# A change to a kernel

A Trainium2 kernel in Tile. Each change is traced through the code before it is run; then its result is given, and at the end why.

## The inputs

From the reference program:

~~~python
kernel_name = 'mk_conv_attn_hybrid_d4_conv_nchw128_9806b4'
~~~

The reference program's inputs, by name, type and shape:

~~~text
x: float32 [4, 128, 64, 64]
L0_conv_w_value: float32 [128, 128]
L0_conv_b_value: float32 [128]
L0_conv_w_off: float32 [128, 256]
L0_conv_b_off: float32 [256]
L0_conv_w_out: float32 [128, 128]
L0_conv_b_out: float32 [128]
L0_conv_bn_gamma: float32 [128]
L0_conv_bn_beta: float32 [128]
L0_conv_bn_mean: float32 [128]
L0_conv_bn_var: float32 [128]
L1_conv_lin1_w: float32 [128, 128]
L1_conv_lin1_b: float32 [128]
L1_conv_dw_w: float32 [128, 1, 3, 3]
L1_conv_dw_b: float32 [128]
L1_conv_fc_in_w: float32 [128, 32]
L1_conv_mam_in_w: float32 [2, 32, 257]
L1_conv_mam_conv_w: float32 [2, 192, 4]
L1_conv_mam_conv_b: float32 [2, 192]
L1_conv_mam_dt_bias: float32 [2, 1]
L1_conv_mam_A_log: float32 [2, 1]
L1_conv_mam_D: float32 [2, 1]
L1_conv_mam_norm_w: float32 [2, 64]
L1_conv_mam_out_w: float32 [2, 64, 32]
L1_conv_fc_out_w: float32 [32, 128]
L1_conv_bn_g: float32 [128]
L1_conv_bn_b: float32 [128]
L1_conv_conv4_w: float32 [128, 128]
L1_conv_conv4_b: float32 [128]
L2_attn_theta_attn: float32 [8]
L2_attn_phi_ffn: float32 [8]
L2_attn_w1: float32 [2048, 8]
L2_attn_b1: float32 [2048]
L2_attn_w2: float32 [128, 2048]
L2_attn_b2: float32 [128]
L2_attn_gamma1: float32 [128]
L2_attn_beta1: float32 [128]
L2_attn_gamma2: float32 [128]
L2_attn_beta2: float32 [128]
L2_ffn_router_w: float32 [128, 8]
L2_ffn_router_b: float32 [8]
L2_ffn_expert_w: float32 [8, 128, 128]
L2_ffn_expert_b: float32 [8, 128]
L3_attn_W1: float32 [256, 16]
L3_attn_b1: float32 [16]
L3_attn_w2: float32 [16, 1]
L3_attn_b2: float32 [1]
L3_ffn_router_w: float32 [128, 8]
L3_ffn_router_b: float32 [8]
L3_ffn_expert_w: float32 [8, 128, 128]
L3_ffn_expert_b: float32 [8, 128]
~~~

## The kernel

This version passes the check below. Parts that the changes do not touch are left out, as marked.

~~~python
from contextlib import ExitStack
import concourse.bass as bass
import concourse.tile as tile
from concourse import mybir
from concourse.masks import make_identity
from concourse._compat import with_exitstack
F32 = mybir.dt.float32
I32 = mybir.dt.int32
AF = mybir.ActivationFunctionType
ALU = mybir.AluOpType
AX = mybir.AxisListType
PSUM = bass.MemoryType.PSUM
DRAM = bass.MemoryType.DRAM
P = 128
NB = 4
HW = 64
L = HW * HW
NT = L // P
WP = HW + 2
NQ = 4352
PADC = WP * (WP + 1)
G, KP, CG = 8, 9, 16
GK = G * KP
NE = 8
FF = 2048
NFC = FF // P
DI = 64
MAGIC = 12582912.0
TWO_PI_HI = 6.28125
TWO_PI_LO = 0.0019353071795864769
INV_TWO_PI = 0.15915494309189535
HALF_PI = 1.5707963267948966
COLS = [
    ("bn0_g", 1), ("bn0_b", 1), ("bn0_m", 1), ("bn0_v", 1), ("b_out", 1),
    ("lin1_b", 1), ("dw_w", 9), ("dw_b", 1), ("bn_g", 1), ("bn_b", 1),
    ("conv4_b", 1), ("norm_w", 1), ("cb_B", 1), ("cb_C", 1),
    ("ffn_b1", NFC), ("ffn_b2", 1), ("att_b1", 1),
]
ROWS = [
    ("b_value", P), ("b_off", G * 27), ("tm_bias", 2 * 192), ("dt_bias", 2),
    ("A_log", 2), ("D", 2), ("theta", 8), ("phi", 8), ("gamma1", P),
    ("beta1", P), ("gamma2", P), ("beta2", P), ("router_b2", NE),
    ("router_b3", NE), ("att_b2", 1),
]
def _places(fields):
    at, out = 0, {}
    for name, n in fields:
        out[name] = slice(at, at + n)
        at += n
# ... lines 50 to 55 stand in the diff
            self.tc, self.engine = tc, engine
        def __getattr__(self, name):
# ... lines 58 to 64 stand in the diff
        self.tc, self.nc, self.ins, self.out = tc, tc.nc, ins, out
        nc = self.nc
        self.const = ctx.enter_context(tc.tile_pool(name="const", bufs=1))
        self.X = self.const.tile([P, NB * L], F32, name="X")
        self.cols = self.const.tile([P, NCOLS], F32, name="cols")
        self.rows = self.const.tile([P, NROWS], F32, name="rows")
        nc.scalar.dma_start(self.cols, ins["cols"])
        nc.scalar.dma_start(self.rows, ins["rows"].partition_broadcast(P))
        self.ident = self.const.tile([P, P], F32, name="ident")
        make_identity(nc, self.ident)
        self.ones = self.const.tile([P, P], F32, name="ones")
        nc.vector.memset(self.ones, 1.0)
        self.eps5 = self.const.tile([P, 1], F32, name="eps5")
        nc.vector.memset(self.eps5, 1e-5)
        self.halfpi = self.const.tile([P, 1], F32, name="halfpi")
        nc.vector.memset(self.halfpi, HALF_PI)
    def col(self, name):
        return self.cols[:, COL[name]]
    def row(self, name):
        return self.rows[:, ROW[name]]
    def load(self, pool, name, shape, view=None, eng=None):
        t = pool.tile(shape, F32, name=f"w_{name}")
        (eng or self.nc.scalar).dma_start(t, self.ins[name] if view is None else view)
        return t
    def layer0(self):
        tc, nc, X = self.tc, self.nc, self.X
        R, R2 = 1, 2
        W, W2 = 2 * R + 3, 2 * R2 + 3
        E = R2 + 1
        NR = HW // 2
        TG = 4
        NQS = NR // TG
        NO = 27
        M = TG * G
        TW = HW + 2 * E
        NWO = P + NO * G
        with ExitStack() as outer:
            fp = outer.enter_context(tc.tile_pool(name="d0x", bufs=1))
            over = fp.tile([1, 1], I32, name="over")
            with ExitStack() as ctx:
                cp = ctx.enter_context(tc.tile_pool(name="d0c", bufs=1))
                sm = ctx.enter_context(tc.tile_pool(name="d0s", bufs=3))
                vp = ctx.enter_context(tc.tile_pool(name="d0v", bufs=1))
                wp = ctx.enter_context(tc.tile_pool(name="d0w", bufs=1))
                qp = ctx.enter_context(tc.tile_pool(name="d0q", bufs=2))
                dram = ctx.enter_context(tc.tile_pool(name="d0d", bufs=1, space=DRAM))
                pa = ctx.enter_context(tc.tile_pool(name="d0pa", bufs=2, space=PSUM))
                pp = ctx.enter_context(tc.tile_pool(name="d0pp", bufs=2, space=PSUM))
                pt = ctx.enter_context(tc.tile_pool(name="d0pt", bufs=2, space=PSUM))
                pc = ctx.enter_context(tc.tile_pool(name="d0pc", bufs=1, space=PSUM))
                pr_ = ctx.enter_context(tc.tile_pool(name="d0pr", bufs=1, space=PSUM))
                for n in range(NB):
                    for h in range(2):
                        s = slice(n * L + h * L // 2, n * L + (h + 1) * L // 2)
                        nc.sync.dma_start(X[:, s], self.ins["x"][n][:, h * L // 2:(h + 1) * L // 2])
# ... lines 120 to 127 left out
                nc.vector.tensor_copy(brow[:, 0:P], self.row("b_value"))
                for dst, src, st in ((w, w_off, 32), (brow, self.row("b_off"), 27)):
                    d5 = dst[:, P:].rearrange("p (a x y g) -> p a x y g", a=3, x=3, y=3)
                    s3 = src.rearrange("p (g j) -> p j g", j=st)
                    for a in range(3):
                        for kx in range(3):
                            j0, step = (2 * kx + a, 6) if a < 2 else (18 + kx, 3)
                            nc.vector.tensor_copy(d5[:, a, kx], s3[:, j0:j0 + 2 * step + 1:step, :])
# ... lines 136 to 191 left out
                def statistics(n, nc):
# ... lines 193 to 199 left out
                    pg = pp.tile([P, 512], F32, name="pg", tag="pp")
# ... lines 201 to 207 left out
                    pg2 = pp.tile([P, 512], F32, name="pg2", tag="pp")
# ... lines 209 to 217 left out
                    pb = pp.tile([P, 512], F32, name="pb", tag="pp")
# ... lines 219 to 224 left out
                for _ in statistics(0, nc):
# ... lines 226 to 232 left out
                def columns(n, q):
                    return slice(n * NR + TG * q, n * NR + TG * (q + 1))
                def tents(om, m, r):
                    D = 2 * r + 1
# ... lines 237 to 239 left out
                    for d in range(-r, r + 1):
                        if abs(d) == r:
                            k = R2 + r - 1
                            nc.scalar.activation(tent[:, d + r, :], o, AF.Relu, bias=shift[:, k:k + 1],
                                                 scale=float(d // r))
                        else:
                            nc.scalar.activation(ab, o, AF.Abs, bias=shift[:, d + R2:d + R2 + 1])
                            nc.scalar.activation(tent[:, d + r, :], ab, AF.Relu, bias=self.ones[:, 0:1],
                                                 scale=-1.0)
                    return tent
                def weights(om, tent, wt, m, r):
                    D = 2 * r + 1
                    N = 2 * r + 3
# ... lines 253 to 256 left out
                    Q = wp.tile([P, D, N, C], F32, name=f"Q{r}", tag="Q")
# ... lines 258 to 265 left out
                    product(Q[:, :, D:N, :], 2, D - 2, D)
# ... lines 267 to 291 left out
                def project(a, k):
# ... lines 293 to 298 left out
                    ps = pp.tile([P, 512], F32, name="psp", tag="pp")
# ... lines 300 to 358 left out
                def exceptions(n):
# ... lines 360 to 377 left out
                    for _ in weights(ocf, tents(ocf, G, R2), wt, G, R2):
# ... lines 379 to 412 left out
                products, wts, read = {}, {}, {}
# ... lines 414 to 417 left out
                def multiply(i, s):
# ... lines 419 to 424 left out
                    products[s] = pr
# ... lines 426 to 428 left out
                def accumulate(i, s):
                    if s == 0:
                        sums[i] = pa.tile([P, TG * P], F32, name="acc")
                    for u in range(W):
                        nc.tensor.matmul(sums[i], self.ident, products[s][:, u, :],
                                         start=(s == 0 and u == 0), stop=(s == W - 1 and u == W - 1))
                def cast(i):
                    at_ = wp.tile([P, TG * P], F32, name="at_")
                    for k in range(TG):
                        ks = slice(k * P, (k + 1) * P)
                        nc.scalar.activation(at_[:, ks], sums[i][:, ks], AF.Copy,
                                             scale=fine[:, i * TG + k:i * TG + k + 1])
# ... lines 441 to 455 left out
                def finish(i, oT):
# ... lines 457 to 460 left out
                    nc.scalar.activation(sl, pO, AF.Silu, bias=bbi, scale=bsc)
                    return sl
                def settle(i, sl):
# ... lines 464 to 472 left out
                before = []
                for r in range(-4, LAST_R + 1):
# ... lines 475 to 499 left out
                    def gathering():
                        for a in before:
                            rank(a)
                        for a in before:
# ... lines 504 to 506 left out
                    for k in range(W):
# ... lines 508 to 522 left out
                        if stat is not None:
                            next(stat, None)
                        if r > 0:
                            if k == 0:
                                for a in before:
# ... lines 528 to 530 left out
                                held = None
                            if k == 2:
                                ohc = [onehot(*which(a), "ohc") for a in before]
                            if k == W - 1:
                                for a, oh in zip(before, ohc):
                                    collect(a, oh)
                        if k == 1:
                            if at_ is not None:
                                turn(r - 1, at_)
                        if r > 0:
                            if held is not None:
                                settle(held[0], finish(*held))
                                held = None
                            if k > 0 and left:
                                i, oh = left.pop(0)
                                held = i, spread(i, oh)
                        if k == TG - 1 and nxt is not None and nxt < NB * NQS:
# ... lines 548 to 555 left out
                        if extra is not None:
                            next(extra, None)
                    before = ahead
# ... lines 559 to 567 left out
                pm = pp.tile([P, 512], F32, name="pm", tag="pp")
# ... lines 569 to 575 left out
    def layer0_gather(self):
        tc, nc, X = self.tc, self.nc, self.X
        for n in range(NB):
            for h in range(2):
                s = slice(n * L + h * L // 2, n * L + (h + 1) * L // 2)
                nc.sync.dma_start(X[:, s], self.ins["x"][n][:, h * L // 2:(h + 1) * L // 2])
        with ExitStack() as ctx:
            cp = ctx.enter_context(tc.tile_pool(name="l0c", bufs=1))
            sm = ctx.enter_context(tc.tile_pool(name="l0s", bufs=2))
# ... lines 585 to 595 left out
            b_off = self.row("b_off")
# ... lines 597 to 622 left out
            for h in range(2):
                hs = slice(64 * h, 64 * h + 64)
                nc.gpsimd.iota(bi[hs].rearrange("p (a b) -> p a b", b=3), pattern=[[0, 3], [1, 3]],
                               base=-1, channel_multiplier=1)
                nc.gpsimd.iota(byi[hs].rearrange("p t (a b) -> p t a b", b=3),
# ... lines 628 to 637 left out
            TQ = 4
            N = TQ * GK
            for n in range(NB):
# ... lines 641 to 668 left out
                for b in range(NQ // P):
                    ps = pt.tile([P, 4, P], F32, name="ps", tag="pt")
                    for k, off in enumerate((0, 1, WP, WP + 1)):
                        s = b * P + off
                        nc.tensor.matmul(ps[:, k, :], XP[:, s:s + P], w_value, start=True, stop=False)
                        nc.tensor.matmul(ps[:, k, :], valid_at(s), self.row("b_value")[0:1, :],
# ... lines 675 to 683 left out
                for q in range(NT // TQ):
# ... lines 685 to 697 left out
                    sxy = ip.tile([P, 2, N], F32, name="sxy")
# ... lines 699 to 706 left out
                    fi = ip.tile([P, 2, N], I32, name="fi")
                    fl = ip.tile([P, 2, N], F32, name="fl")
                    up = ip.tile([P, 2, N], F32, name="up")
# ... lines 710 to 718 left out
                    idx = ip.tile([P, N], I32, name="idx", bufs=2)
# ... lines 720 to 722 left out
                    w4 = ip.tile([P, N, 4], F32, name="w4", bufs=2)
# ... lines 724 to 732 left out
                    for h in range(TQ // 4):
# ... lines 734 to 755 left out
                        nc.scalar.activation(sl, pO, AF.Silu, bias=bbi, scale=bsc)
# ... lines 757 to 759 left out
    def layer1(self):
# ... lines 761 to 763 left out
        NG = 8
        GS = NT // NG
        with ExitStack() as ctx:
# ... lines 767 to 772 left out
            pp = ctx.enter_context(tc.tile_pool(name="l1pp", bufs=1, space=PSUM))
# ... lines 774 to 783 left out
            for t, name in ((taps, "taps4"), (out_wT, "out_wT"), (fc_out, "fc_out")):
                nc.scalar.dma_start(t, self.ins[name])
# ... lines 786 to 799 left out
            nc.scalar.activation(nA, self.row("A_log"), AF.Exp)
# ... lines 801 to 804 left out
            CG = pp.tile([P, 2, 512], F32, name="CG")
            YP = pp.tile([P, 2, 512], F32, name="YP")
# ... lines 807 to 815 left out
            def lines(n, b):
# ... lines 817 to 820 left out
                r0, r1 = 8 * b + 1, min(8 * b + 9, HW)
                if b == 0:
                    nc.gpsimd.memset(lp[:, 0, :], 0.0)
                    r0 = 0
# ... lines 825 to 828 left out
                for r, k in ([(0, 1), (1, 8)] if b == 0 else [(r0, r1 - r0)]):
# ... lines 830 to 836 left out
            def conv(n, b, k):
                lp = lps[n, b]
                if k == 0:
                    co = gp.tile([P, 8, HW], F32, name="co")
                    cos[n, b] = co
                    nc.scalar.activation(co, lp[:, 0:8, 0:HW], AF.Copy, scale=dw[:, 0:1])
# ... lines 843 to 846 left out
            def features(n, b):
# ... lines 848 to 853 left out
                for m in range(4):
                    ms = slice(32 * m, 32 * m + 32)
# ... lines 856 to 875 left out
            def take(g, j):
                q = groups[g]
                psv = q.pt
                nc.vector.tensor_tensor(
                    q.tm[:, j, :].rearrange("p (k d e) -> p d k e", k=3, d=2),
                    psv[:, :, 0:192].rearrange("p d (k e) -> p d k e", k=3),
                    self.row("tm_bias").rearrange("p (d k e) -> p d k e", d=2, k=3), ALU.add)
                nc.vector.tensor_tensor(q.u[:, j, :], psv[:, :, 192], self.row("dt_bias"), ALU.add)
# ... lines 884 to 905 left out
            def lengths(g):
# ... lines 907 to 909 left out
                nc.scalar.activation(e, e, AF.Exp)
                nc.vector.tensor_scalar(w, e, 1.0, None, ALU.add)
                nc.scalar.activation(lg, w, AF.Ln)
# ... lines 913 to 931 left out
            def sums(g):
# ... lines 933 to 939 left out
                q.cs = small("cs")
                q.tot, q.wd = small("tot"), small("wd")
                nc.vector.tensor_copy(q.cs, ps[:, 0:8].rearrange("p (d j) -> p j d", d=2))
                nc.vector.tensor_copy(q.tot, ps[:, 8:16].rearrange("p (j d) -> p j d", d=2))
                nc.vector.tensor_sub(q.wd, q.tot, q.cs)
            def decays(g):
# ... lines 946 to 948 left out
                nc.scalar.activation(q.ecs, q.cs, AF.Exp)
                nc.scalar.activation(q.wd, q.wd, AF.Exp)
                for dr in range(2):
                    hs = slice(64 * dr, 64 * dr + 64)
                    nc.scalar.activation(q.et[hs, :], q.tot[hs, :, dr], AF.Exp)
# ... lines 954 to 962 left out
            def skips(g):
                q = groups[g]
                xv = q.tm[:, :, 0:128].rearrange("p j (d e) -> p j d e", d=2)
                for dr in range(2):
                    nc.scalar.activation(xv[:, :, dr, :], xv[:, :, dr, :], AF.Copy,
                                         scale=self.row("D")[:, dr:dr + 1])
            def masks(g):
                q = groups[g]
                q.lm = gp.tile([P, 2, GS, P], F32, name="lm")
                for dr in range(2):
# ... lines 973 to 975 left out
                    nc.scalar.activation(q.lm[:, dr].rearrange("p j t -> p (j t)"), ps, AF.Exp)
# ... lines 977 to 980 left out
            def block(q, dr, j):
                b = j if dr == 0 else GS - 1 - j
                return q.C[64 * dr:64 * dr + 64, b * P:(b + 1) * P]
            def pairs(g, j):
                q = groups[g]
                for dr in range(2):
                    nc.tensor.matmul(CG[:, dr, j * P:(j + 1) * P], q.B[64 * dr:64 * dr + 64, j * P:(j + 1) * P],
                                     block(q, dr, j), start=True, stop=True)
            state, weighted, outs = {}, {}, {}
            def weigh(g, j):
# ... lines 991 to 996 left out
            def update(g, j):
# ... lines 998 to 1006 left out
                for dr in range(2):
                    nc.tensor.matmul(YP[:, dr, c:c + 64], block(q, dr, j), state[0][64 * dr:64 * dr + 64, :],
# ... lines 1009 to 1032 left out
            def behind(n, p):
# ... lines 1034 to 1045 left out
                nc.scalar.activation(ss, ss, AF.Ln, bias=self.eps5, scale=1.0 / DI)
                nc.scalar.activation(ss, ss, AF.Exp, scale=-0.5)
# ... lines 1048 to 1074 left out
            N = NB * NG
# ... lines 1076 to 1078 left out
            for G in range(-AHEAD, N + 1):
                here = 0 <= G < N
                soon = 0 <= G + 1 < N
                later = 0 <= G + 2 < N
                first = 0 <= G + 3 < N
                now = divmod(G + AHEAD, NG) if G + AHEAD < N else None
                nxt = divmod(G + AHEAD + 1, NG) if G + AHEAD + 1 < N else None
                last = divmod(G + AHEAD - 1, NG) if 0 <= G + AHEAD - 1 < N else None
# ... lines 1087 to 1091 left out
                for j in range(GS):
# ... lines 1093 to 1099 left out
                    if last is not None and j == 0:
                        co = cos[last]
                        nc.scalar.activation(co, co, AF.Silu, bias=self.col("dw_b"))
                    if j == 0 and (later or soon or last is not None):
                        nc.scalar.preload_act_table_set("natural_log_exp_and_others")
                    if now is not None and j == 0:
                        conv(*now, 0)
                    if here:
# ... lines 1108 to 1112 left out
                        elif soon:
                            pairs(G + 1, 0)
                        weigh(G, j)
                    if 0 <= G - 1 < N and j == 0:
# ... lines 1117 to 1119 left out
                    if first:
# ... lines 1121 to 1134 left out
                    if now is not None:
                        for k in ((1, 2), (3, 4), (5, 6), (7, 8))[j]:
                            conv(*now, k)
                    if first:
                        take(G + 3, j)
                    if nxt is not None and j == 1:
                        lines(*nxt)
                    if last is not None and j == 2:
# ... lines 1143 to 1145 left out
                    for b in list(backs):
                        if next(b, b) is b:
                            backs.remove(b)
            for b in backs:
                for _ in b:
# ... lines 1151 to 1166 left out
            def gate(k):
                ks = slice(k * 512, (k + 1) * 512)
# ... lines 1169 to 1190 left out
    def flip(self):
        tc, nc, X = self.tc, self.nc, self.X
        with ExitStack() as ctx:
            sp = ctx.enter_context(tc.tile_pool(name="flip", bufs=3))
            pp = ctx.enter_context(tc.tile_pool(name="flipp", bufs=4, space=PSUM))
            for k in range(NB * 8):
                ps = pp.tile([P, 512], F32, name="psf")
# ... lines 1198 to 1206 left out
    def ln_stats(self, pool, t, g, tag=""):
# ... lines 1208 to 1220 left out
        nc.scalar.activation(rstd, rstd, AF.Sqrt, bias=self.eps5, scale=1.0 / P)
# ... lines 1222 to 1228 left out
    def ln_scalar(self, pool, dst, t, g):
# ... lines 1230 to 1233 left out
        for k in range(g):
            nc.scalar.activation(dst[:, k, :], t[:, k, :], AF.Identity, bias=nmr[:, k:k + 1],
                                 scale=rstd[:, k:k + 1])
    def cos(self, pool, dst, src, shape, name):
# ... lines 1238 to 1244 left out
        nc.scalar.activation(dst, dst, AF.Sin, bias=self.halfpi, scale=-1.0)
    def layer2(self):
# ... lines 1247 to 1249 left out
        with ExitStack() as ctx:
            cp = ctx.enter_context(tc.tile_pool(name="l2c", bufs=1))
            ap = ctx.enter_context(tc.tile_pool(name="l2a", bufs=2))
            sm = ctx.enter_context(tc.tile_pool(name="l2s", bufs=3))
# ... lines 1254 to 1260 left out
            w1v = self.ins["ffn_w1T"].rearrange("q (m k f) -> q m k f", k=NK, f=P)
# ... lines 1262 to 1269 left out
            self.cos(cp, cphi, self.row("phi"), [P, 8], "cphi")
            def bcast(name):
                return self.row(name).unsqueeze(1).to_broadcast([P, GT, P])
            def attend(g):
# ... lines 1274 to 1277 left out
                nc.gpsimd.tensor_tensor(c, u.rearrange("p t (h q) -> p (t h) q", q=8),
                                        self.row("theta").unsqueeze(1).to_broadcast([P, GT * 16, 8]), ALU.add)
# ... lines 1280 to 1296 left out
            def feed(g, x1, q8):
                for h in range(GT // 4):
# ... lines 1299 to 1305 left out
                    def hidden(m):
                        phs = []
                        for k in range(NK):
                            ks = slice(32 * k, 32 * k + 8)
# ... lines 1310 to 1327 left out
                    for m in range(1, NFC // NK):
                        new = hidden(m)
                        summed(*now)
                        now = new
# ... lines 1332 to 1344 left out
            held = attend(0)
            for g in range(1, NB * NT // GT):
                ahead = attend(g)
                feed(*held)
                held = ahead
            feed(*held)
    def moe(self, layer):
# ... lines 1352 to 1355 left out
        with ExitStack() as ctx:
            cp = ctx.enter_context(tc.tile_pool(name=f"m{layer}c", bufs=1))
            sm = ctx.enter_context(tc.tile_pool(name=f"m{layer}s", bufs=2))
# ... lines 1359 to 1376 left out
            nc.scalar.dma_start(ew[LAST:P, :], self.ins[f"expert_b{layer}"].rearrange("e c -> (e c)").unsqueeze(0))
            nc.scalar.dma_start(rw[LAST:P, :], self.ins["rows"][ROW[f"router_b{layer}"]].unsqueeze(0))
# ... lines 1379 to 1388 left out
            def route(g):
# ... lines 1390 to 1394 left out
                for k in range(GT):
                    nc.scalar.activation(v[:, k, 0:LAST], t[:, k, 0:LAST], AF.Identity,
                                         bias=nmr[:, k:k + 1], scale=rstd[:, k:k + 1])
# ... lines 1398 to 1410 left out
                nc.scalar.activation(pr, pr, AF.Exp)
# ... lines 1412 to 1415 left out
                one = sm.tile(sh, F32, name="one")
                mx = sm.tile([P, 2, GT], F32, name="mx")
                rk = sm.tile([P, GT], F32, name="rk")
                for k in range(2):
                    nc.vector.tensor_reduce(mx[:, k, :], pr, AX.X, ALU.max)
                    nc.vector.tensor_tensor(one, pr, across(mx[:, k, :]), ALU.is_equal)
                    nc.vector.tensor_tensor(one, one, rank.unsqueeze(1).to_broadcast(sh), ALU.mult)
                    nc.vector.tensor_reduce(rk, one, AX.X, ALU.max)
                    nc.vector.tensor_tensor(one, one, across(rk), ALU.is_equal)
                    if k == 0:
                        nc.vector.scalar_tensor_tensor(pr, one, -2.0, pr, ALU.mult, ALU.add)
                        nc.vector.tensor_tensor(gate, one, across(mx[:, 0, :]), ALU.mult)
                    else:
                        nc.vector.tensor_tensor(one, one, across(mx[:, 1, :]), ALU.mult)
                        nc.vector.tensor_add(gate, gate, one)
                nc.vector.tensor_add(m, mx[:, 0, :], mx[:, 1, :])
                nc.vector.reciprocal(m, m)
                nc.vector.tensor_tensor(gate, gate, across(m), ALU.mult)
                return g, vT, gate
            def experts(g, vT, gate):
                for k in range(GT):
                    tk = T[:, g * GT + k, :]
                    pex = pe.tile([P, NE, P], F32, name="pex")
                    for h in range(2):
                        nc.tensor.matmul(pex[:, 4 * h:4 * h + 4, :], vT[:, k, :],
                                         ew[:, 512 * h:512 * (h + 1)], start=True, stop=True)
                    x = xp.tile([P, NE, P], F32, name="x", bufs=4)
                    nc.vector.tensor_tensor(x, pex, gate[:, k, :].unsqueeze(2).to_broadcast([P, NE, P]), ALU.mult)
                    if k % 4 == 3:
                        y = xp.tile([P, P], F32, name="y")
                        nc.vector.tensor_reduce(y, x.rearrange("p e c -> p c e"), AX.X, ALU.add)
                        nc.gpsimd.tensor_tensor(tk, tk, y, ALU.add)
                    else:
                        for w in (4, 2, 1):
                            nc.gpsimd.tensor_tensor(x[:, 0:w, :], x[:, 0:w, :], x[:, w:2 * w, :], ALU.add)
                        nc.gpsimd.tensor_tensor(tk, tk, x[:, 0, :], ALU.add)
            held = route(0)
            for g in range(1, NB * NT // GT):
                ahead = route(g)
                experts(*held)
                held = ahead
            experts(*held)
    def attention(self):
        tc, nc = self.tc, self.nc
        T = self.X.rearrange("p (t c) -> p t c", c=P)
        LAST = P - 1
        SETS = ((slice(0, 64), 0, 6), (slice(64, 96), 6, 11), (slice(96, 128), 11, 16))
        LIMIT = 4.0e8
        with ExitStack() as outer:
            dram = outer.enter_context(tc.tile_pool(name="a3d", bufs=1, space=DRAM))
            fp = outer.enter_context(tc.tile_pool(name="a3x", bufs=1))
            kept = dram.tile([P, NB * L], F32, name="kept")
            for n in range(NB):
                nc.sync.dma_start(kept[:, n * L:(n + 1) * L], self.X[:, n * L:(n + 1) * L])
            over = fp.tile([1, 1], I32, name="over")
            with ExitStack() as ctx:
                cp = ctx.enter_context(tc.tile_pool(name="r3c", bufs=1))
# ... lines 1473 to 1478 stand in the diff
                w1g = self.load(cp, "att_w1g", [P, P], view=self.ins["att_w1g"][:, 0, :])
                w2z = self.load(cp, "att_w2z", [P, 56])
                keep = cp.tile([P, P], F32, name="keep")
                nc.gpsimd.memset(keep, 1.0)
                nc.gpsimd.affine_select(out=keep, in_=keep, compare_op=ALU.is_gt, fill=0.0, base=0,
                                        pattern=[[1, P]], channel_multiplier=-1)
                wf = cp.tile([P, P], F32, name="wf")
                wg = cp.tile([P, P], F32, name="wg")
                cw = cp.tile([P, 1], F32, name="cw")
                sb = cp.tile([P, 1], F32, name="sb")
                with tc.tile_pool(name="r3m", bufs=1) as mp:
                    pi = mp.tile([P, 6], I32, name="pi")
                    bits = mp.tile([P, 6], F32, name="bits")
                    nc.gpsimd.iota(pi, pattern=[[0, 6]], base=0, channel_multiplier=1)
                    for k in range(6):
                        nc.vector.tensor_scalar(pi[:, k:k + 1], pi[:, k:k + 1], k, 1,
                                                ALU.arith_shift_right, ALU.bitwise_and)
                    nc.vector.tensor_copy(bits, pi)
                    has = mp.tile([P, 2, 16], F32, name="has")
                    nc.vector.memset(has, 0.0)
                    for hs, a0, a1 in SETS:
                        nc.vector.tensor_copy(has[hs, 0, a0:a1], bits[hs, 0:a1 - a0])
                        nc.vector.tensor_scalar(has[hs, 1, a0:a1], bits[hs, 0:a1 - a0], -1.0, 1.0,
                                                ALU.mult, ALU.add)
                    last = mp.tile([P, P], F32, name="last")
                    nc.vector.tensor_copy(last, self.ident[:, LAST:P].to_broadcast([P, P]))
                    wd = mp.tile([P, 2, 16], F32, name="wd")
                    ps = aux("psl")
                    for k, w in enumerate((w1f, w1g)):
                        nc.tensor.matmul(ps[:, k * 16:(k + 1) * 16], last, w[:, 0:16], start=True, stop=True)
                        nc.vector.tensor_sub(wd[:, k, :], w[:, 0:16], ps[:, k * 16:(k + 1) * 16])
                    sel = mp.tile([16, 4, P], F32, name="sel")
                    ps = aux("psk")
                    for k in range(4):
                        src = has[:, k, :] if k < 2 else wd[:, k - 2, :]
                        nc.tensor.transpose(ps[0:16, k * P:(k + 1) * P], src, self.ident)
                    nc.vector.tensor_copy(sel.rearrange("p k c -> p (k c)"), ps[0:16, :])
                    bl = mp.tile([16, P], F32, name="bl")
                    nc.vector.memset(bl, 0.0)
                    nc.vector.tensor_copy(bl[:, LAST:P], self.col("att_b1")[0:16, :])
                    nc.vector.tensor_add(sel[:, 3, :], sel[:, 3, :], bl)
                    w2 = w2z[0:16, 24:25]
                    ps = aux("psw")
                    nc.tensor.matmul(ps[:, 0:P], sel[:, 2, :], sel[:, 0, :], start=True, stop=True)
                    nc.tensor.matmul(ps[:, P:2 * P], sel[:, 3, :], sel[:, 0, :], start=True, stop=True)
                    nc.tensor.matmul(ps[:, 2 * P:2 * P + 1], sel[:, 1, :], w2, start=True, stop=True)
                    nc.vector.tensor_copy(wf, ps[:, 0:P])
                    nc.vector.tensor_copy(wg, ps[:, P:2 * P])
                    nc.vector.tensor_copy(cw, ps[:, 2 * P:2 * P + 1])
                    ps = aux("psb")
                    nc.tensor.matmul(ps[:, 0:1], self.ones[0:16, :], w2, start=True, stop=True)
                    nc.vector.tensor_add(sb, ps[:, 0:1], self.row("att_b2"))
                bp = ctx.enter_context(tc.tile_pool(name="r3b", bufs=1))
                sp = ctx.enter_context(tc.tile_pool(name="r3t", bufs=1))
                sm = ctx.enter_context(tc.tile_pool(name="r3s", bufs=2))
                rp = ctx.enter_context(tc.tile_pool(name="r3r", bufs=1))
                ep = ctx.enter_context(tc.tile_pool(name="r3e", bufs=3))
                stats = []
                for q in range(NB * NT // 8):
                    stats.append(self.ln_stats(sp, T[:, 8 * q:8 * q + 8, :], 8, q))
                tc.keep_in_program_order(nc.scalar.preload_act_table_set("natural_log_exp_and_others"))
                top = cp.tile([P, NB * 8, 2], F32, name="top")
                vs = [cp.tile([P, 4, P], F32, name=f"v_{q}") for q in range(8)]
                for v in vs:
                    nc.gpsimd.memset(v[:, :, LAST:P], 1.0)
                nc = InOrder(tc)
                pieces = {}
                def prepare(n, q):
                    v = vs[q]
                    for k in range(4):
                        t = n * NT + 4 * q + k
                        mean, rstd = stats[t // 8]
                        nc.vector.tensor_scalar(v[:, k, 0:LAST], T[:, t, 0:LAST], mean[:, t % 8:t % 8 + 1],
                                                rstd[:, t % 8:t % 8 + 1], ALU.subtract, ALU.mult)
                    yield
                    pd = aux("psx")
                    for k in range(4):
                        nc.tensor.transpose(pd[:, k * P:(k + 1) * P], v[:, k, :], self.ident)
                    vT = rp.tile([P, 512], F32, name="vT", bufs=1)
                    nc.vector.tensor_copy(vT, pd)
                    yield
                    out = {"v": v}
                    for k, (to, m) in enumerate((("F", wf), ("G", wg))):
                        ps = aux("psy")
                        nc.tensor.matmul(ps, m, vT, start=True, stop=True)
                        t = bp.tile([P, 512], F32, name=f"{to}_{q}")
                        nc.scalar.activation(t, ps, AF.Exp, scale=2.0)
                        out[to] = t
                        yield
                        nc.vector.tensor_reduce(top[:, 8 * n + q, k:k + 1], t, AX.X, ALU.max)
                    w = bp.tile([P, 512], F32, name=f"N_{q}")
                    nc.gpsimd.tensor_scalar(w, t, cw, None, ALU.mult)
# ... lines 1571 to 1599 stand in the diff
                    if jt >= 4 * ib:
                        ds = slice(lo * P, (lo + 1) * P)
                        nc.vector.tensor_mul(e[:, ds], e[:, ds], keep)
                    return n, ib, jt, cs, e
                acc = [None]
                def weigh(n, ib, jt, cs, e):
                    if jt == 0:
                        acc[0] = pp.tile([P, 512], F32, name="acc")
                    a = acc[0]
                    nc.tensor.matmul(a[:, cs], pieces[n, jt // 4]["v"][:, jt % 4, :], e[:, cs],
                                     start=(jt == 0), stop=(jt == 4 * ib + 3), skip_group_check=True)
                    if jt < 4 * ib + 3:
                        return
                    aT = ep.tile([P, 512], F32, name="aT", bufs=1)
                    nc.vector.tensor_copy(aT, a)
                    return n, ib, aT
                def settle(n, ib, aT):
                    z = aux("z")
                    for s in range(4):
                        nc.tensor.transpose(z[:, s * P:(s + 1) * P], aT[:, s * P:(s + 1) * P], self.ident)
                    z = z.rearrange("p (s c) -> p s c", c=P)
                    den = sm.tile([P, 4], F32, name="den")
                    nc.vector.tensor_scalar(den, z[:, :, LAST], 1e-10, None, ALU.add)
                    nc.vector.reciprocal(den, den)
                    zl = sm.tile([P, 4], F32, name="zl")
                    nc.vector.tensor_reduce(zl, z[:, :, 0:LAST], AX.X, ALU.add)
                    nc.vector.tensor_mul(zl, zl, den)
                    t0 = n * NT + 4 * ib
                    for s in range(4):
                        tt = T[:, t0 + s, 0:LAST]
                        nc.vector.scalar_tensor_tensor(tt, z[:, s, 0:LAST], den[:, s:s + 1], tt, ALU.mult, ALU.add)
                    tl = T[:, t0:t0 + 4, LAST]
                    nc.vector.tensor_sub(tl, tl, zl)
# ... lines 1633 to 1642 stand in the diff
                    ahead, left = (prepare(*order[k + 1]), PARTS) if k + 1 < len(order) else (None, 0)
# ... lines 1644 to 1650 stand in the diff
                for k in range(len(stages)):
                    step(None)
                nc = self.nc
                m = cp.tile([P, 1], F32, name="m")
                nc.vector.tensor_reduce(m, top.rearrange("p a b -> p (a b)"), AX.X, ALU.max)
                ps = aux("psm")
                nc.tensor.transpose(ps[0:1, 0:P], m, self.ident)
                mm = cp.tile([1, 1], F32, name="mm")
                nc.vector.tensor_reduce(mm, ps[0:1, 0:P], AX.X, ALU.max)
                nc.vector.tensor_scalar(mm, mm, LIMIT, -1.0, ALU.is_le, ALU.mult)
                nc.vector.tensor_scalar(over, mm, 1.0, None, ALU.add)
            flag = nc.values_load(over, skip_runtime_bounds_check_because="0 or 1, and only compared")
            with tc.If(flag > 0):
                for n in range(NB):
                    nc.sync.dma_start(self.X[:, n * L:(n + 1) * L], kept[:, n * L:(n + 1) * L])
                self.attention_tanh()
    def attention_tanh(self):
        tc, nc = self.tc, self.nc
        T = self.X.rearrange("p (t c) -> p t c", c=P)
        with ExitStack() as ctx:
            cp = ctx.enter_context(tc.tile_pool(name="a3c", bufs=1))
            bp = ctx.enter_context(tc.tile_pool(name="a3b", bufs=1))
            sm = ctx.enter_context(tc.tile_pool(name="a3s", bufs=2))
            hp = ctx.enter_context(tc.tile_pool(name="a3h", bufs=6))
            ep = ctx.enter_context(tc.tile_pool(name="a3e", bufs=3))
            pm = ctx.enter_context(tc.tile_pool(name="a3pm", bufs=1, space=PSUM))
            ps_ = ctx.enter_context(tc.tile_pool(name="a3ps", bufs=3, space=PSUM))
            po = ctx.enter_context(tc.tile_pool(name="a3po", bufs=1, space=PSUM))
            w1f = self.load(cp, "att_w1f", [P, P])
            w1g = self.load(cp, "att_w1g", [P, 8, P])
            w2z = self.load(cp, "att_w2z", [P, 56])
            keep = cp.tile([P, P], F32, name="keep")
            nc.gpsimd.memset(keep, 1.0)
            nc.gpsimd.affine_select(out=keep, in_=keep, compare_op=ALU.is_gt, fill=0.0, base=0,
                                    pattern=[[1, P]], channel_multiplier=-1)
            for n in range(NB):
                tn = T[:, n * NT:(n + 1) * NT, :]
                v1 = bp.tile([P, NT, P + 1], F32, name="v1")
                nc.gpsimd.memset(v1[:, :, P:P + 1], 1.0)
                vT = bp.tile([P, L], F32, name="vT")
                for q in range(4):
                    qs = slice(8 * q, 8 * q + 8)
                    self.ln(sm, v1[:, qs, 0:P], tn[:, qs, :], 8)
                for q in range(8):
                    ps = pm.tile([P, 512], F32, name="psx", tag="psx")
                    for k in range(4):
                        nc.tensor.transpose(ps[:, k * P:(k + 1) * P], v1[:, 4 * q + k, 0:P], self.ident)
                    nc.scalar.copy(vT[:, q * 512:(q + 1) * 512], ps)
                fr = bp.tile([P, L], F32, name="fr")
                for q in range(8):
                    ps = pm.tile([P, 512], F32, name="psx", tag="psx")
                    nc.tensor.matmul(ps, w1f, vT[:, q * 512:(q + 1) * 512], start=True, stop=True)
                    nc.vector.tensor_copy(fr[:, q * 512:(q + 1) * 512], ps)
                gb = bp.tile([P, L // 8], F32, name="gb")
# ... lines 1705 to 1709 left out
                for ib in range(8):
                    acc = [po.tile([P, 512], F32, name=f"acc{s}") for s in range(4)]
                    def weigh(jt, lo, e):
                        for s in range(lo, 4):
                            nc.tensor.matmul(acc[s][:, 0:P + 1], e[:, s * P:(s + 1) * P], v1[:, jt, :],
                                             start=(jt == 0), stop=(jt == 4 * ib + s))
                    held = None
                    for jt in range(4 * ib + 4):
                        lo = max(0, jt - 4 * ib)
                        cs = slice(lo * P, 512)
                        sc = ps_.tile([P, 512], F32, name="sc")
                        for r in range(4):
                            for c in range(4):
                                m = 16 * jt + 4 * c + r
                                th = hp.tile([P, 512], F32, name="th")
                                nc.scalar.activation(th[:, cs], fr[:, ib * 512 + lo * P:(ib + 1) * 512],
                                                     AF.Tanh, bias=gb[:, m:m + 1])
                                nc.tensor.matmul(sc[32 * c:32 * c + 32, cs], w2z[:, 24 - 8 * r:56 - 8 * r],
                                                 th[:, cs], start=(r == 0), stop=(r == 3))
                        if held is not None:
                            weigh(*held)
                        e = ep.tile([P, 512], F32, name="e")
                        nc.scalar.activation(e[:, cs], sc[:, cs], AF.Exp, bias=self.row("att_b2"))
                        if jt >= 4 * ib:
                            ds = slice(lo * P, (lo + 1) * P)
                            nc.vector.tensor_mul(e[:, ds], e[:, ds], keep)
                        held = (jt, lo, e)
                    weigh(*held)
                    for s in range(4):
                        den = sm.tile([P, 1], F32, name="den")
                        nc.vector.tensor_scalar(den, acc[s][:, P:P + 1], 1e-10, None, ALU.add)
                        nc.vector.reciprocal(den, den)
                        tt = tn[:, 4 * ib + s, :]
                        nc.vector.scalar_tensor_tensor(tt, acc[s][:, 0:P], den, tt, ALU.mult, ALU.add)
@with_exitstack
def tile_conv_attn_hybrid(ctx: ExitStack, tc: tile.TileContext, ins: dict, out: bass.AP):
    k = Kernel(ctx, tc, ins, out)
# ... lines 1747 to 1753 left out
def _lay_out(np, i):
# ... lines 1755 to 1769 left out
    a["rows"] = np.concatenate([np.reshape(r, -1) for r in (
# ... lines 1771 to 1806 left out
def kernel(**inputs):
# ... lines 1808 to 1811 left out
    arrays, ins = {}, {}
    for name, a in _lay_out(_np, inputs).items():
        arrays[f"in_{name}_dram"] = a
        ins[name] = nc.dram_tensor(f"in_{name}_dram", a.shape, mybir.dt.from_np(a.dtype), kind="ExternalInput").ap()
    out = nc.dram_tensor("out_0_dram", (NB, P, L), F32, kind="ExternalOutput").ap()
    with tile.TileContext(nc) as tc:
        tile_conv_attn_hybrid(tc, ins, out)
    r = _run(nc, [arrays], core_ids=[0])
    return r.results[0]["out_0_dram"].reshape(NB, P, HW, HW)
~~~

## The check

Each version is built for the chip and then run in the instruction-level simulator with its race detector on. The run must end, and the outputs must be finite and agree with the reference within bounds. A version can fail by a data race, a semaphore race, a deadlock, NaN or inf, wrong values, a read of memory that it has not written, or a refusal by the build. The simulator fills memory that was never written with NaN and refuses most reads of bytes that still belong to an earlier tile. Tile gives a tile its slot at its first write; tiles of one tag take their slots in the order in which the code first writes them, while other ready work may be reordered; a deadlock over slots is found when the kernel is built. The race detector takes semaphore waits and drains, with what follows from them, as order. Queue order serves between TensorE's matmuls and transposes, except in the row-tile case below; on another engine it does not order a compute instruction's write after an earlier compute instruction's read, whatever the distance. It also counts as data races, when nothing orders them, two engines on one PSUM bank and 32-partition quadrant, reads included; two matmuls from different row tiles of one tiling mode into one bank and quadrant; and two Pool instructions in which different Q7 cores both read or both write the same 16 partitions, the cores being counted from each operand's start partition. A wait on an engine's compute instruction covers its earlier compute instructions. Most reads of SBUF or PSUM bytes last written under another tensor's name are refused, padding included.

## Change 1, to the kernel above

~~~diff
--- before.py
+++ after.py
@@ -50,6 +50,7 @@
     return out, at
 COL, NCOLS = _places(COLS)
 ROW, NROWS = _places(ROWS)
+ENDED = mybir.DependencyInfo(mybir.DependencyClass.Sync, mybir.DependencyReason.DATA)
 class InOrder:
     class Engine:
         def __init__(self, tc, engine):
@@ -58,7 +59,7 @@
             op = getattr(self.engine, name)
             return lambda *args, **kwargs: self.tc.keep_in_program_order(op(*args, **kwargs))
     def __init__(self, tc):
-        for name in ("tensor", "vector", "scalar", "gpsimd"):
+        for name in ("tensor", "vector", "scalar", "gpsimd", "sync"):
             setattr(self, name, self.Engine(tc, getattr(tc.nc, name)))
 class Kernel:
     def __init__(self, ctx, tc, ins, out):
@@ -1473,6 +1474,8 @@
                 pp = ctx.enter_context(tc.tile_pool(name="r3p", bufs=1, space=PSUM))
                 def three(name, tag):
                     return pp.tile([P, 3, 512], F32, name=name, tag=tag)
+                def two(name):
+                    return pp.tile([P, 2, 512], F32, name=name, tag="num")
                 def aux(name):
                     return pp.tile([P, 512], F32, name=name, tag="aux")
                 w1f = self.load(cp, "att_w1f", [P, P])
@@ -1571,29 +1574,55 @@
                     out["N"] = w
                     pieces[n, q] = out
                     yield
-                def fractions(n, ib, jt):
-                    lo = max(0, jt - 4 * ib)
-                    cs = slice(lo * P, 512)
-                    f, g = pieces[n, ib], pieces[n, jt // 4]
-                    jr = slice(jt % 4 * P, (jt % 4 + 1) * P)
-                    den = three("den", "den")
-                    for k, (hs, _, _) in enumerate(SETS):
-                        nc.tensor.matmul(den[:, k, cs], g["G"][hs, jr], f["F"][hs, cs],
-                                         start=True, stop=True)
-                    r = rp.tile([P, 3, 512], F32, name="r", bufs=3)
-                    nc.scalar.activation(r[:, :, cs], den[:, :, cs], AF.Ln)
-                    nc.scalar.activation(r[:, :, cs], r[:, :, cs], AF.Exp, scale=-1.0)
-                    return n, ib, jt, lo, cs, jr, f, g, r
-                def rest(n, ib, jt, lo, cs, jr, f, g, r):
-                    num = three("num", "num")
-                    for k, (hs, _, _) in enumerate(SETS):
-                        nc.tensor.matmul(num[:, k, cs], g["N"][hs, jr], f["F"][hs, cs],
-                                         start=True, stop=True)
-                    nc.vector.tensor_mul(r[:, :, cs], r[:, :, cs], num[:, :, cs])
-                    q = ep.tile([P, 512], F32, name="q", bufs=3)
-                    nc.gpsimd.tensor_tensor(q[:, cs], r[:, 0, cs], r[:, 1, cs], ALU.add)
-                    nc.gpsimd.tensor_tensor(q[:, cs], q[:, cs], r[:, 2, cs], ALU.add)
-                    return n, ib, jt, lo, cs, q
+                def products(block, before):
+                    den = num = None
+                    if block is not None:
+                        n, ib, jt = block
+                        lo = max(0, jt - 4 * ib)
+                        den = slice(lo * P, 512), pieces[n, ib]["F"], pieces[n, jt // 4]["G"], \
+                            slice(jt % 4 * P, (jt % 4 + 1) * P), three("den", "den")
+                    if before is not None:
+                        n0, ib0, jt0, lo0, cs0, r0 = before
+                        num = cs0, pieces[n0, ib0]["F"], pieces[n0, jt0 // 4]["N"], \
+                            slice(jt0 % 4 * P, (jt0 % 4 + 1) * P), (pp.tile([P, 512], F32, name="num0"), two("num"))
+                    def bank(x, k):
+                        if x is den:
+                            return x[4][:, k, x[0]]
+                        return x[4][0][:, x[0]] if k == 0 else x[4][1][:, k - 1, x[0]]
+                    lead = {}
+                    between = None
+                    for first, x, k, row in (
+                            (True, den, 0, 0), (True, num, 0, 32), (True, den, 1, 64), (True, den, 2, 96),
+                            (False, num, 1, 64), (False, num, 2, 96), (False, num, 0, 0), (False, den, 0, 32)):
+                        if x is None:
+                            continue
+                        rows = slice(row, row + 32)
+                        op = nc.tensor.matmul(bank(x, k), x[2][rows, x[3]], x[1][rows, x[0]],
+                                              start=first or k > 0, stop=not first or k > 0,
+                                              skip_group_check=True)
+                        if k == 0 and first:
+                            lead[id(x)] = op.ins.name
+                        elif k == 0:
+                            if between is None:
+                                between = nc.sync.nop()
+                                for name in lead.values():
+                                    tc.add_manual_dep(between.ins, name, ENDED, reason="one bank, other rows")
+                            tc.add_manual_dep(op.ins, between.ins.name, ENDED, reason="one bank, other rows")
+                    held = out = None
+                    if den is not None:
+                        cs, p = den[0], den[4]
+                        r = rp.tile([P, 3, 512], F32, name="r", bufs=3)
+                        nc.scalar.activation(r[:, :, cs], p[:, :, cs], AF.Ln)
+                        nc.scalar.activation(r[:, :, cs], r[:, :, cs], AF.Exp, scale=-1.0)
+                        held = n, ib, jt, lo, cs, r
+                    if num is not None:
+                        nc.vector.tensor_mul(r0[:, 0, cs0], r0[:, 0, cs0], bank(num, 0))
+                        nc.vector.tensor_mul(r0[:, 1:3, cs0], r0[:, 1:3, cs0], num[4][1][:, :, cs0])
+                        q = ep.tile([P, 512], F32, name="q", bufs=3)
+                        nc.gpsimd.tensor_tensor(q[:, cs0], r0[:, 0, cs0], r0[:, 1, cs0], ALU.add)
+                        nc.gpsimd.tensor_tensor(q[:, cs0], q[:, cs0], r0[:, 2, cs0], ALU.add)
+                        out = n0, ib0, jt0, lo0, cs0, q
+                    return held, out
                 def power(n, ib, jt, lo, cs, q):
                     e = ep.tile([P, 512], F32, name="e")
                     nc.scalar.activation(e[:, cs], q[:, cs], AF.Exp, scale=-2.0, bias=sb)
@@ -1633,10 +1662,11 @@
                 order = [(n, q) for n in range(NB) for q in range(8)]
                 for _ in prepare(*order[0]):
                     pass
-                stages = [rest, lambda *a: a, power, weigh, settle]
+                stages = [products, lambda *a: a, power, weigh, settle]
                 held = [None] * len(stages)
-                def step(new):
-                    for k in range(len(stages)):
+                def step(block):
+                    held[0], new = products(block, held[0])
+                    for k in range(1, len(stages)):
                         new, held[k] = (stages[k](*held[k]) if held[k] is not None else None), new
                 PARTS = 5
                 for k, (n, ib) in enumerate(order):
@@ -1644,7 +1674,7 @@
                     rounds = 4 * ib + 4
                     first = 4 + len(stages) if ib == 7 else 0
                     for jt in range(rounds):
-                        step(fractions(n, ib, jt))
+                        step((n, ib, jt))
                         while jt >= first and left > PARTS * (rounds - 1 - jt) // (rounds - first):
                             next(ahead)
                             left -= 1
~~~

### Trace

1. The diff, hunk by hunk.
- `ENDED`: a Sync/DATA dependency constant.
- `InOrder` also wraps `sync`.
- `two(name)`: PSUM tile [P, 2, 512] under tag "num" in pool `r3p` (bufs=1).
- `fractions` and `rest` merge into `products(block, before)`. The set-0 matmul (rows 0:64) becomes two 32-row matmuls that accumulate in one bank. `num` becomes `num0` (tag "num0") plus `two("num")`. An SP `nop` named `between` carries manual edges. The single `tensor_mul` becomes two.
- `stages[0]` becomes `products`; `step(block)` calls it directly and loops from k=1.
- The round loop passes `(n, ib, jt)`.

2. PSUM space. A [P, 512] F32 tile is 2048 bytes per partition, one bank. Printed tags before: den 3, num 3, aux 1, acc 1, in total 8. After: den 3, num 2 (`three("num", "num")` is removed, so `two` sizes the tag), num0 1, aux 1, acc 1. That is 6144 + 4096 + 2048 + 2048 + 2048 = 16384 bytes, exactly the 8 banks. It fits.

3. The eight matmuls, with `start=first or k > 0` and `stop=not first or k > 0`.
- m1 den bank 0, rows 0:32, start, no stop
- m2 num0, rows 32:64, start, no stop
- m3 den bank 1, rows 64:96, start and stop
- m4 den bank 2, rows 96:128, start and stop
- m5 num[:,0], rows 64:96, start and stop
- m6 num[:,1], rows 96:128, start and stop
- m7 num0, rows 0:32, no start, stop
- m8 den bank 0, rows 32:64, no start, stop

Does the sum match the old one? Den bank 0 is m1 + m8 and num0 is m2 + m7, each rows 0:64, the first entry of `SETS`. No other start lands in those two banks between the halves, so the written-bits stay set. Stationary [32, 128] and moving [32, at most 512] start on the same partition, 0, 32, 64 or 96; the output covers 128 partitions within one bank. The operands are legal.

4. Same bank, other row tile, inside one call. The pairs are m1/m8 and m2/m7. The Trainium skill, "PSUM — Partial Sum Buffer", states that TensorE writes from different row tiles into one bank and quadrant collide unless software orders them. `lead` holds m1 and m2. At m7, `between = nc.sync.nop()` gets a Sync edge on each lead, then m7 and m8 get a Sync edge on `between`. The argument order matches: the first argument is the instruction that depends. The same page warns that an increment on a trailing nop is no completion signal for its own engine. Here the nop stands on SP and waits for the matmuls' own completion increments, so its signal follows them. The chain m1, m2 → nop → m7, m8 consists of semaphore waits and closes both pairs.

5. Same bank across calls. Each tile is bufs=1, so m1 of call t+1 writes the bank that m8 of call t wrote from row 32. The new `den` tile takes its slot only after `nc.scalar.activation(r[:, :, cs], p[:, :, cs], AF.Ln)` has read the old one, and that Ln waits on m8. Likewise m2 of t+1 follows `tensor_mul(r0[:, 0, cs0], ..., bank(num, 0))`, which waits on m7. The other banks keep one row tile each. Den is read by ScalarE alone and num by VectorE alone, each multiply with one PSUM input. Ordered through the readers.

6. Can the nop close a cycle? Order on PE: m1 to m6, then m7 waits on SP. SP waits on m1 and m2. m1 waits on the previous Ln, m2 on the previous first multiply and m5 on the previous second multiply; these depend on matmuls of earlier calls only. On SP the neighbours are the `kept` DMAs before and the `tc.If` body after. Each DMA reads `X[:, n*L:(n+1)*L]` as left by earlier layers and waits on nothing in this loop. `keep_in_program_order` chains the nops in call order, the order of their leads. No cycle appears. `nc = self.nc` comes after the last `step(None)`, so the wrapped `nc.sync` is in force for all calls. How the builder lowers an edge to a nop is not printed.

7. The pipeline by hand.
- Call (0,0,0): `before` is None, so `num` is None and only m1, m3, m4, m8 run; `lead` has one name. `held[0]` = (0,0,0,0, 0:512, r), `new` = None.
- Call (0,0,1): lo=1, den columns 128:512; num for jt0=0 over 0:512. `bank` takes `x[0]` per operand, so the widths stay separate. `out` goes to `held[1]`.
- Middle, (1,3,13): lo=1, keys from `pieces[1,3]` columns 128:256; num for jt0=12 has lo0=0 and key columns 0:128.
- Across images, (1,0,0) with before (0,7,31): distinct names `n` and `n0` keep them apart; cs0 = 384:512.
- First `step(None)`: `den` is None, m2, m5, m6, m7 run. `x is den` is false for the num tuple, and `held[0]` becomes None. Second `step(None)`: both None, all eight skipped, (None, None) is returned.

Old timing: `rest` of block t ran in step t+1, stage k in step t+1+k. New timing is the same: `out` of block t appears in step t+1, the pass-through in t+2, `power` t+3, `weigh` t+4, `settle` t+5. Five trailing steps still reach the last `settle`. `len(stages)` stays 5, so `first` = 9 for ib=7.

8. Who writes the moved reads? `pieces[n0, ib0]["F"]` and `["N"]` are now looked up one step later. The dict is keyed by (n, q), so the lookup returns the same tiles. The piece for (n, ib+1) is finished by the end of block ib: at jt = rounds−1 the bound is 0 and `left` drains to 0. Slot `F_0`/`N_0` of image n+1 is written from jt ≥ 9 of ib=7, after the reads of `N_0` at jt ≤ 3, numbered one step later at most jt=4. `F_7` is read by the num of (0,7,31) in step (1,0,0), long before `prepare(1,7)`. `r0` is fully written over `cs0` by Ln and Exp in the previous call; with bufs=3 two `r` tiles are live. The two multiplies cover planes 0 and 1:3, and the shape [P, 2, cs0] matches `num[4][1][:, :, cs0]`. Nothing unwritten is read.

9. Removed waits. The old wide multiply waited on three num matmuls; the two new ones wait on m7 and on m5, m6. The first Pool add reads planes 0 and 1 and so depends on both multiplies through the tile `r0`. Only the summation grouping of set 0 changes, an fp32 rounding effect.

10. Weighing. No printed line gives a certain fault. The riskiest new accesses are m7 and m8, accumulating from another row tile into banks that m2 and m1 opened; `tc.add_manual_dep(op.ins, between.ins.name, ENDED, ...)` with the edges on `lead` closes them. The remaining risks, all only possible, are a data race if those edges do not become semaphore waits, then a build refusal over the nop or the manual edges. The forecast is a pass.

Verdict before the run: it passes the check (chance of passing: 72 in 100).

### Result

The version passed the check. It also gave the right result on a Trainium2 chip.

## Why change 1 passed

A near version failed with a data race:

~~~text
PsumBankConflict: PSUM bank conflict (core 0): PE WRITE(den_52446) and the earlier PE WRITE(den_52446) both use PSUM bank 1, partitions 0-31, and nothing orders them: the earlier instruction is PE instruction #5320 and engine PE is only synchronized with PE instructions through #5319. PSUM collision: two Tensor Engine matmuls from different row tiles (stationary operands at SBUF partitions 0 and 32, tiling mode 32x128) write the same PSUM bank quadrant (partitions 0-127 and 0-127) without ordering. The PE array runs different row tiles of one tiling mode concurrently; on trn2 this is NRT error 1004 (PSUM_COLLISION) at 4 or more fp32 columns per matmul and silently wrong sums at 1-2 columns.
[cut]
~~~

From that version to this one (the hunks that bear on the fault; one other is left out):

~~~diff
--- before.py
+++ after.py
@@ -51,4 +51,5 @@
 COL, NCOLS = _places(COLS)
 ROW, NROWS = _places(ROWS)
+ENDED = mybir.DependencyInfo(mybir.DependencyClass.Sync, mybir.DependencyReason.DATA)
 class InOrder:
     class Engine:
@@ -1589,12 +1590,23 @@
                             return x[4][:, k, x[0]]
                         return x[4][0][:, x[0]] if k == 0 else x[4][1][:, k - 1, x[0]]
-                    for first, x, h in ((True, den, 0), (True, num, 1), (False, num, 0), (False, den, 1)):
-                        for k, rows, start, stop in (
-                                (0, slice(32 * h, 32 * h + 32), first, not first),
-                                (1, slice(64, 96), True, True), (2, slice(96, 128), True, True)):
-                            if x is None or (k and h):
-                                continue
-                            nc.tensor.matmul(bank(x, k), x[2][rows, x[3]], x[1][rows, x[0]],
-                                             start=start, stop=stop, skip_group_check=True)
+                    lead = {}
+                    between = None
+                    for first, x, k, row in (
+                            (True, den, 0, 0), (True, num, 0, 32), (True, den, 1, 64), (True, den, 2, 96),
+                            (False, num, 1, 64), (False, num, 2, 96), (False, num, 0, 0), (False, den, 0, 32)):
+                        if x is None:
+                            continue
+                        rows = slice(row, row + 32)
+                        op = nc.tensor.matmul(bank(x, k), x[2][rows, x[3]], x[1][rows, x[0]],
+                                              start=first or k > 0, stop=not first or k > 0,
+                                              skip_group_check=True)
+                        if k == 0 and first:
+                            lead[id(x)] = op.ins.name
+                        elif k == 0:
+                            if between is None:
+                                between = nc.sync.nop()
+                                for name in lead.values():
+                                    tc.add_manual_dep(between.ins, name, ENDED, reason="one bank, other rows")
+                            tc.add_manual_dep(op.ins, between.ins.name, ENDED, reason="one bank, other rows")
                     held = out = None
                     if den is not None:
~~~

The change splits the first entry of `SETS` (rows 0:64) into two 32-row matmuls that accumulate in one PSUM bank: `(True, den, 0, 0)` with `(False, den, 0, 32)`, and `(True, num, 0, 32)` with `(False, num, 0, 0)`. The deciding rule is in the Trainium skill, "PSUM — Partial Sum Buffer": TensorE writes from different row tiles into one bank and quadrant collide unless software orders them. The message states the same rule.

The near version issued those halves in queue order only, from `((True, den, 0), (True, num, 1), (False, num, 0), (False, den, 1))`. Its message names two PE writes to `den_52446`, stationary operands at partitions 0 and 32, with PE synchronized only through #5319 while the earlier write is #5320. In that loop the only writes to `den` from rows 0:32 and 32:64 are the two halves of `den[:, 0]`, which collide even in the first call, where `num` is None.

This version records both opening matmuls in `lead`, makes `between = nc.sync.nop()` depend on them with `ENDED` (class Sync), and makes each closing matmul depend on the nop through `tc.add_manual_dep(op.ins, between.ins.name, ENDED, ...)`. The order thus consists of semaphore waits on the matmuls' completion. The `num` pair without these edges would likely collide too; the near version left it unordered as well, but the message shown names only `den`. Reordering the matmuls without the edges was also not run.

The trace in hindsight. Step 4 decided it: it named both same-bank pairs and closed them with the chain through `between`, the lines the near version lacks. The bank counts of step 2 stand: the old tags give 3 + 3 + 1 + 1 = 8 and the new ones 3 + 2 + 1 + 1 + 1 = 8. Step 6 rested on unprinted lowering of edges to a nop. The pass settles the doubts of step 10: the build accepts the nop and the edges, and the detector takes them as order.

To carry over. When one contraction is split into matmuls whose operands start on different 32-partition row tiles and accumulate in the same PSUM bank, check that a semaphore chain from the first matmul's completion reaches the second, or that an explicit drain on TensorE stands between them; TensorE queue order does not serve there.
